# A change to a kernel

A Trainium2 kernel in raw Bass. Each change is traced through the code before it is run; then its result is given, and at the end why.

## The inputs

The reference program's inputs, by name, type and shape:

~~~text
x: float32 [8, 128, 256]
fside_S2_0: float32 [128]
ctx_2048: float32 [8, 128, 256]
L0_attn_Wq: float32 [256, 256]
L0_attn_Wk: float32 [256, 64]
L0_attn_Wv: float32 [256, 64]
L0_attn_Wo: float32 [256, 256]
L0_xattn_k: float32 [16, 256]
L0_ffn_w1: float32 [1024, 256]
L0_ffn_w2: float32 [1024, 256]
L0_ffn_w3: float32 [256, 1024]
~~~

## The kernel

This version passes the check below. Parts that the changes do not touch are left out, as marked.

~~~python
import concourse.bass as bass
import concourse.mybir as mybir
from contextlib import ExitStack
F32 = mybir.dt.float32
BF16 = mybir.dt.bfloat16
F16 = mybir.dt.float16
ALU = mybir.AluOpType
ACT = mybir.ActivationFunctionType
AX = mybir.AxisListType
P = 128
B = 8
C = 256
CK = C // P
NH, NKV, HD = 16, 4, 16
GRP = NH // NKV
QKW = (NH + NKV) * HD
QKVW = QKW + NKV * HD
PARTS = 6
AUG = 6
STK = PARTS * HD + AUG
VP = 3
VA = HD + 1
NV = 5
G, NI = 16, 8
U = 4
FF = 1024
FK = FF // P
QG = 64
QB = 127.0
LN_EPS = 1e-5
Q_EPS = 1e-5
ROUND = 12582912.0
T_COS, T_SIN, T_ID, T_MASK, T_AUG, T_SEL = 0, QKW, 2 * QKW, 2 * QKW + P, 2 * QKW + 2 * P, 2 * QKW + 2 * P + (NH + NKV) * AUG
T_END = T_SEL + NH
def at_step(stage, b, *which):
    if 0 <= b < B:
        stage(b, *which)
def decoder_layer(nc, x, ctx_t, skip, filt, wqkv, wo, w1t, w2t, w3t, table, out):
    with ExitStack() as stack:
        def sb(name, shape, dt=F32):
            return stack.enter_context(nc.sbuf_tensor(name, shape, dt))
        sems = {}
        def sem(name):
            if name not in sems:
                sems[name] = stack.enter_context(nc.semaphore(name))
            return sems[name]
# ... lines 47 to 53 left out
        xs = sb("xs", [P, B, C])
# ... lines 55 to 98 left out
        w3f = sb("w3f", [P, FK, C])
        w1s = sb("w1s", [P, CK, FF], BF16)
        w2s = sb("w2s", [P, CK, FF], BF16)
        w3s = sb("w3s", [P, FK, C], BF16)
        asum = sb("asum", [P, 3])
        sw = sb("sw", [P, 3])
        NX, NF = C // QG, FF // QG
        st3 = sb("st3", [P, 2, 6])
        mv3 = sb("mv3", [P, 2, 2])
        ve3 = sb("ve3", [P, 2])
        rs3 = sb("rs3", [P, 2])
        x3n = raw[:, :, 0:C]
        xam = sb("xam", [P, 2, NX])
        xrc = sb("xrc", [P, 2, NX])
        xsc = sb("xsc", [P, 2, NX])
        xv = rot[:, :, 0:C]
        xq = rest[:, :, 0:C]
        xhi = sb("xhi", [P, 2, CK, P], F16)
        xlo = sb("xlo", [P, 2, CK, P], F16)
        gate = pT[:, :, :].rearrange("p (u h) t -> p u (h t)", u=2)
        hid = pTh[:, :, :, :].rearrange("p u h t -> p (u h t)").bitcast(F32).rearrange("p (u f) -> p u f", u=2)
        hq = kv[:, :, :, :, :, :].rearrange("p u k b i j -> p u (k b i j)")
        hy = z[:, :, :, :, :, :].rearrange("p u k b i j -> p u (k b i j)")
        ham = sb("ham", [P, 2, NF])
        hrc = sb("hrc", [P, 2, NF])
        hsc = sb("hsc", [P, 2, NF])
        hinv = sb("hinv", [P, 2])
        htop = sb("htop", [P, 2])
        hrel = sb("hrel", [P, 2, NF])
        hout = sb("hout", [P, 2])
        hv = sb("hv", [P, 2, FF])
        hhi = sb("hhi", [P, 2, FK, P], F16)
        hlo = sb("hlo", [P, 2, FK, P], F16)
        res = sb("res", [P, 2, C])
        wabs = hhi[:, :, :, :].rearrange("p u k t -> p (u k t)")
        ident = tab[:, T_ID:T_ID + P]
        ring = stack.enter_context(nc.psum_tensor("ring", [P, 4, 512], F32))
        pq = stack.enter_context(nc.psum_tensor("pq", [P, 2 * 512], BF16))
        pt = stack.enter_context(nc.psum_tensor("pt", [P, 512], F32))
        pproj = stack.enter_context(nc.psum_tensor("pproj", [P, 512], F32))
        pacc = stack.enter_context(nc.psum_tensor("pacc", [P, 512], F32))
        pt_bf = pt[:, :].bitcast(BF16)
        block = stack.enter_context(nc.Block())
        def split(t, n):
            return t.rearrange("p (g e) -> p g e", g=n)
        def repeat(t):
            return t[:, :].rearrange("p (o k) -> p o k", o=1).broadcast_to([P, GRP, P])
        def over(t, n):
            return t.rearrange("p (g o) -> p g o", o=1).broadcast_to([P, t.shape[1], n])
        @block.sync
        def _(sp):
            sp.dma_start(xs[:, 0, :], x[0, :, :]).then_inc(sem("x_in0"), 16)
            sp.dma_start(wqkv_s[:, :, :], wqkv.rearrange("(k p) n -> p k n", p=P)).then_inc(sem("wqkv_in"), 16)
            sp.dma_start(xs[:, 1, :], x[1, :, :]).then_inc(sem("x_in1"), 16)
            sp.dma_start(xs[:, 2:B, :], x[2:B, :, :].rearrange("b p c -> p b c")).then_inc(sem("x_in2"), 16)
            sp.dma_start(wo_s[:, :, :], wo.rearrange("(k p) n -> p k n", p=P)).then_inc(sem("wo_in"), 16)
            sp.dma_start(skip_b[:, :], skip.rearrange("(o d) -> o d", o=1).broadcast_to([P, P])).then_inc(sem("skip_in"), 16)
            sp.dma_start(cT[:, :, :, :].rearrange("p k b d -> p k (b d)"),
                         ctx_t.rearrange("(k p) n -> p k n", p=P)).then_inc(sem("ctx_in"), 16)
            for name, w, dst in (("w1_in", w1t, w1f), ("w2_in", w2t, w2f), ("w3_in", w3t, w3f)):
                sp.dma_start(dst[:, :, :], w.rearrange("(k p) n -> p k n", p=P)).then_inc(sem(name), 16)
            for u in range(U):
                sp.dma_start(toep[:, u, :], filt[u, :, :]).then_inc(sem(f"toep_in{u}"), 16)
            with sp.Fori(1, G // U) as n:
                for u in range(U):
                    sp.wait_ge(sem("conv_done"), n * U + (u + 1 - U))
                    src = filt[bass.ds(n * U + u, 1), :, :].rearrange("o p c -> (o p) c")
                    sp.dma_start(toep[:, u, :], src).then_inc(sem(f"toep_in{u}"), 16)
            for b in range(B):
                sp.wait_ge(sem("out_ready"), b + 1)
                sp.dma_start(out[b, :, :], res[:, b % 2, :]).then_inc(sem(f"out_stored{b % 2}"), 16)
            for u in range(2):
                sp.wait_ge(sem(f"out_stored{u}"), 16 * B // 2)
        @block.tensor
        def _(pe):
            mm, tr = nc.tensor.matmul, nc.tensor.transpose
            def t_x(b):
                u = b % 2
                pe.wait_ge(sem("xn_ready"), b + 1)
                if b >= 1:
                    pe.wait_ge(sem("raw_ready"), b)
                if b >= 5:
                    pe.wait_ge(sem("osum_ready"), 2 * (b - 4))
                for k in range(CK):
                    last = tr(pproj[:, k * P:(k + 1) * P], xn[:, u, k * P:(k + 1) * P], ident)
                last.then_inc(sem("xnT_ps"), 1)
            owner = []
            def pt_owner(name, value):
                owner[:] = [(name, value)]
            def pt_free(e):
                for name, value in owner:
                    e.wait_ge(sem(name), value)
            def qkv(b):
                u = b % 2
                pe.wait_ge(sem("xnT_ready"), b + 1)
                if b == 0:
                    pe.wait_ge(sem("wqkv_in"), 16)
                for k in range(CK):
                    last = mm(pproj[:, 0:QKVW], xnT[:, u, k, :], wqkv_s[:, k, :], start=(k == 0), stop=(k == CK - 1))
                last.then_inc(sem("qkv_ps"), 1)
            def t_q(b, r):
                u = b % 2
                if r == 0:
                    pe.wait_ge(sem("k_hi_ready"), 2 * (b + 1))
                    pe.wait_ge(sem("k_mid_ready"), b + 1)
                    pe.wait_ge(sem("low_ready"), 2 * (b + 1))
                if b or r:
                    pe.wait_ge(sem(f"qT_ready{1 - r}"), b + r)
                for i in range(8):
                    last = tr(pq[0:STK, i * P:(i + 1) * P], qk[u][:, 8 * r + i, :], ident_bf[:, :])
                last.then_inc(sem("qT_ps"), 1)
            def t_k(b):
                u = b % 2
                pt_free(pe)
                for g in range(NKV):
                    last = tr(pt_bf[0:STK, g * P:(g + 1) * P], qk[u][:, NH + g, :], ident_bf[:, :])
                last.then_inc(sem("kT_ps"), 1)
                pt_owner("kT_ready", b + 1)
            def scores(b, r):
# ... lines 218 to 224 left out
                for j in range(2):
# ... lines 226 to 228 left out
                    for i in range(GRP):
                        last = mm(bank[:, i * P:(i + 1) * P], qT[0:STK, u, g * GRP + i, :], kT[0:STK, u, g, :],
                                  start=False, stop=(i == GRP - 1))
                last.then_inc(sem("scores_ps"), 1)
            def t_m(b):
                u = b % 2
                pe.wait_ge(sem("nm_ready"), 2 * (b + 1))
                pt_free(pe)
                tr(pt_bf[:, 0:P], nm_parts[:, u, :], ident_bf[:, :]).then_inc(sem("nmT_ps"), 1)
                pt_owner("nmT_ready", b + 1)
            def scores_t(b, r):
# ... lines 240 to 243 left out
                for j in range(2):
# ... lines 245 to 248 left out
                    for i in range(GRP):
                        last = mm(bank[:, i * P:(i + 1) * P], sel_bf[:, g * GRP + i, :], nmT[:, u, :],
                                  start=False, stop=(i == GRP - 1))
                last.then_inc(sem("scoresT_ps"), 1)
            def values(b, r):
                u = b % 2
# ... lines 255 to 264 left out
                for i in range(8):
                    h = 8 * r + i
                    for part in (pTh, pTl):
                        last = mm(bank[:, i * VP * VA:(i + 1) * VP * VA], part[:, u, h, :],
                                  vaug[:, b % NV, h // GRP, :, :].rearrange("p c d -> p (c d)"),
                                  start=(part is pTh), stop=(part is pTl))
                last.then_inc(sem("values_ps"), 1)
            def t_a(b):
                u = b % 2
                pe.wait_ge(sem("at_ready"), b + 1)
                for k in range(CK):
                    last = tr(pacc[:, k * P:(k + 1) * P], at[:, u, k * P:(k + 1) * P], ident)
                last.then_inc(sem("atT_ps"), 1)
            def project(b):
                u = b % 2
                pe.wait_ge(sem("atT_ready"), b + 1)
                if b == 0:
                    pe.wait_ge(sem("wo_in"), 16)
                for k in range(CK):
                    last = mm(pacc[:, 0:C], atT[:, u, k, :], wo_s[:, k, :], start=(k == 0), stop=(k == CK - 1))
                last.then_inc(sem("proj_ps"), 1)
            def t_v(b):
                u = b % 2
                pe.wait_ge(sem("vn_ready"), b + 1)
                pt_free(pe)
                for k in range(CK):
                    last = tr(pt[:, k * P:(k + 1) * P], vn[:, u, k * P:(k + 1) * P], ident)
                last.then_inc(sem("vT_ps"), 1)
                pt_owner("vT_ready", b + 1)
            pe.wait_ge(sem("table_in"), 16)
# ... lines 295 to 311 left out
            def conv(n, u, later):
                pe.wait_ge(sem(f"toep_in{u}"), n * 16 + 16)
                pe.wait_ge(sem("kv_ready"), n * (CK * U) + CK * (u + 1))
                if later:
                    pe.wait_ge(sem("z_ready"), n * (CK * U) + CK * (u - 1))
                kvu = kv[:, u % 2, :, :, :, :].rearrange("p k b i j -> p k (b i j)")
                mm(ring[:, 2 * (u % 2), :], toep[:, u, 0:P], kvu[:, 0, :], start=True, stop=True)
                mm(ring[:, 2 * (u % 2) + 1, :], toep[:, u, P:C], kvu[:, 0, :], start=True, stop=False)
                mm(ring[:, 2 * (u % 2) + 1, :], toep[:, u, 0:P], kvu[:, 1, :], start=False, stop=True)\
                    .then_inc(sem("conv_done"), 1)
            for u in range(U):
# ... lines 323 to 327 left out
            def t_o(b):
# ... lines 329 to 333 left out
                n = 0
                for part in (oT, skc):
                    for k in range(CK):
                        last = mm(pt[:, k * P:(k + 1) * P], part[:, k, b, :], ident, is_transpose=True,
                                  start=(n == 0), stop=(n >= CK), skip_group_check=True)
                        n += 1
                last.then_inc(sem("conv_ps"), 1)
                pt_owner("x3_ready", b + 1)
            def t_xq(b):
                u = b % 2
                pe.wait_ge(sem("xq_ready"), b + 1)
                pt_free(pe)
                for k in range(CK):
                    last = mm(pt[:, k * P:(k + 1) * P], xq[:, u, k * P:(k + 1) * P], ident, is_transpose=True,
                              start=(k == 0), stop=(k == CK - 1))
                last.then_inc(sem("xqT_ps"), 1)
            def less_xhi(b):
                u = b % 2
                pe.wait_ge(sem("xhi_ready"), b + 1)
                mm(pt[:, 0:C], neg_ident_bf[:, :], xhi[:, u, :, :].rearrange("p k t -> p (k t)"), start=False, stop=True,
                   skip_group_check=True)\
                    .then_inc(sem("xlo_ps"), 1)
                pt_owner("xlo_ready", b + 1)
            def up(b):
                u = b % 2
                pe.wait_ge(sem("xlo_ready"), b + 1)
                if b == 0:
                    pe.wait_ge(sem("signs_ready"), 3)
                    pe.wait_ge(sem("z_ready"), G * CK)
                for w, m in ((w1s, 0), (w2s, 1)):
                    if b >= 1:
                        pe.wait_ge(sem(("gate_ready", "hid_ready")[m]), b)
                    for f in range(2):
                        n = 0
                        for part in (xhi, xlo):
                            for k in range(CK):
                                last = mm(ring[:, 2 * m + f, :], part[:, u, k, :], w[:, k, f * 512:(f + 1) * 512],
                                          start=(n == 0), stop=(n == 2 * CK - 1))
                                n += 1
                    last.then_inc(sem(("gate_ps", "up_ps")[m]), 1)
            def t_h(b):
                u = b % 2
                pe.wait_ge(sem("hq_ready"), b + 1)
                if b >= 1:
                    pe.wait_ge(sem("hlo_ready"), 2 * b)
                else:
                    pe.wait_ge(sem("qT_ready1"), B)
                    pe.wait_ge(sem("raw_ready"), B)
                for k in range(FK):
                    bank = (hT0, hT1)[k // 4]
                    last = mm(bank[:, (k % 4) * P:(k % 4 + 1) * P], hq[:, u, k * P:(k + 1) * P], ident,
                              is_transpose=True, start=(k % 4 == 0), stop=(k % 4 == 3))
                    if k % 4 == 3:
                        last.then_inc(sem("hT_ps"), 1)
            def less_hhi(b):
                u = b % 2
                for j in range(2):
                    pe.wait_ge(sem("hhi_ready"), 2 * b + j + 1)
                    mm((hT0, hT1)[j], neg_ident_bf[:, :], hhi[:, u, 4 * j:4 * j + 4, :].rearrange("p k t -> p (k t)"),
                       start=False, stop=True, skip_group_check=True).then_inc(sem("hlo_ps"), 1)
            def down(b):
                u = b % 2
                if b >= 1:
                    pe.wait_ge(sem("out_ready"), b)
                n = 0
                for j in range(2):
                    pe.wait_ge(sem("hlo_ready"), 2 * b + j + 1)
                    for part in (hhi, hlo):
                        for k in range(4 * j, 4 * j + 4):
                            last = mm(pacc[:, 0:C], part[:, u, k, :], w3s[:, k, :], start=(n == 0), stop=(n == 2 * FK - 1))
                            n += 1
                last.then_inc(sem("down_ps"), 1)
            hT0 = pq[:, :].bitcast(F32)
            hT1 = pproj[:, :]
            pe.wait_ge(sem("asum_ready"), 3)
            pe.wait_ge(sem("ones_ready"), 1)
            pe.wait_ge(sem("x2_ready"), B)
            mm(pacc[:, 0:3], mean_ones[:, :], asum[:, :], start=True, stop=True).then_inc(sem("sw_ps"), 1)
            pe.wait_ge(sem("sw_ready"), 1)
            pe.wait_ge(sem("neg_ready"), 1)
            for s in range(-3, B + 1):
                at_step(t_o, s + 3)
                at_step(up, s)
                at_step(t_xq, s + 1)
                at_step(t_h, s - 1)
                at_step(less_xhi, s + 1)
                at_step(less_hhi, s - 1)
                at_step(down, s - 1)
        @block.scalar
        def _(act):
            copy = nc.scalar.copy
            act.dma_start(tab[:, :], table).then_inc(sem("table_in"), 16)
            def e_x(b):
                u = b % 2
                act.wait_ge(sem("xnT_ps"), b + 1)
                if b >= 2:
                    act.wait_ge(sem("qkv_ps"), b - 1)
                copy(xnT[:, u, :, :].rearrange("p k t -> p (k t)"), pproj[:, 0:C]).then_inc(sem("xnT_ready"), 1)
            def e_qkv(b):
                u = b % 2
                act.wait_ge(sem("qkv_ps"), b + 1)
                if b >= 2:
                    act.wait_ge(sem("rot_ready"), b - 1)
                    act.wait_ge(sem("vrest_ready"), b - 1)
                copy(raw[:, u, :], pproj[:, 0:QKVW]).then_inc(sem("raw_ready"), 1)
            def v_hi(b):
                act.wait_ge(sem("raw_ready"), b + 1)
                if b == 0:
                    act.wait_ge(sem("vaug_ones"), 2)
                if b >= NV:
                    act.wait_ge(sem("values_ps"), 2 * (b - NV + 1))
                copy(vaug[:, b % NV, :, 0, 0:HD], split(raw[:, b % 2, QKW:QKVW], NKV)).then_inc(sem("vhi_ready"), 1)
            def v_mid(b):
                act.wait_ge(sem("vrest_ready"), b + 1)
                copy(vaug[:, b % NV, :, 1, 0:HD], vrest[:, b % 2, :, :]).then_inc(sem("vmid_ready"), 1)
            def hi_parts(b):
# ... lines 450 to 453 left out
                if b >= 2:
                    act.wait_ge(sem("kT_ps"), b - 1)
                q = split(rot[:, u, 0:NH * HD], NH)
                k = split(rot[:, u, NH * HD:QKW], NKV)
                dst = qk[u][:, 0:NH, 0:3 * HD].rearrange("p h (s d) -> p h s d", s=3)
                copy(dst, q.rearrange("p h (o d) -> p h o d", o=1).broadcast_to([P, NH, 3, HD])).then_inc(sem("hi_ready"), 1)
# ... lines 460 to 463 left out
            def mids(b):
                u = b % 2
                act.wait_ge(sem("rest_ready"), b + 1)
                q = split(rest[:, u, 0:NH * HD], NH)
                k = split(rest[:, u, NH * HD:QKW], NKV)
                dst = qk[u][:, 0:NH, 3 * HD:5 * HD].rearrange("p h (s d) -> p h s d", s=2)
                copy(dst, q.rearrange("p h (o d) -> p h o d", o=1).broadcast_to([P, NH, 2, HD]))\
                    .then_inc(sem("mid_ready"), 1)
                kd = qk[u][:, NH:NH + NKV, :]
                copy(kd[:, :, HD:2 * HD], k).then_inc(sem("mid_ready"), 1)
                copy(kd[:, :, 4 * HD:5 * HD], k).then_inc(sem("k_mid_ready"), 1)
            def e_k(b):
                u = b % 2
                act.wait_ge(sem("kT_ps"), b + 1)
                if b >= 2:
                    act.wait_ge(sem("scoresT_ps"), 2 * (b - 1))
                copy(kT[0:STK, u, :, :].rearrange("p g t -> p (g t)"), pt_bf[0:STK, 0:NKV * P]).then_inc(sem("kT_ready"), 1)
            def e_q(b):
                u = b % 2
                act.wait_ge(sem("qT_ps"), 2 * b + 2)
                if b >= 2:
                    act.wait_ge(sem("scoresT_ps"), 2 * (b - 1))
                copy(qT[0:STK, u, 8:NH, :].rearrange("p h t -> p (h t)"), pq[0:STK, :]).then_inc(sem("qT_ready1"), 1)
            def e_m(b):
                u = b % 2
                act.wait_ge(sem("nmT_ps"), b + 1)
                if b >= 2:
                    act.wait_ge(sem("scoresT_ps"), 2 * (b - 1))
                copy(nmT[:, u, :], pt_bf[:, 0:P]).then_inc(sem("nmT_ready"), 1)
            def exps(b, r):
                u = b % 2
                act.wait_ge(sem("scoresT_ps"), 2 * b + r + 1)
                if b >= 2:
                    act.wait_ge(sem("values_ps"), 2 * (b - 2) + r + 1)
                src = ring[:, 2 * r:2 * r + 2, :].rearrange("p g t -> p (g t)")
                nc.scalar.activation(pTh[:, u, 8 * r:8 * r + 8, :].rearrange("p h t -> p (h t)"), src, ACT.Exp)\
                    .then_inc(sem("ph_ready"), 1)
                if b >= 1:
                    act.wait_ge(sem("pl_ready"), 2 * (b - 1) + r + 1)
                nc.scalar.activation(pT[:, 8 * r:8 * r + 8, :].rearrange("p h t -> p (h t)"), src, ACT.Exp)\
                    .then_inc(sem("exp_done"), 1)
            def e_a(b):
                u = b % 2
                act.wait_ge(sem("atT_ps"), b + 1)
                if b >= 2:
                    act.wait_ge(sem("proj_ps"), b - 1)
                copy(atT[:, u, :, :].rearrange("p k t -> p (k t)"), pacc[:, 0:C]).then_inc(sem("atT_ready"), 1)
            def e_v(b):
                act.wait_ge(sem("vT_ps"), b + 1)
                copy(vT[:, :, b, :], pt[:, 0:C].rearrange("p (k t) -> p k t", k=CK)).then_inc(sem("vT_ready"), 1)
            for s in range(-3, B + 2):
# ... lines 515 to 526 left out
                at_step(e_v, s - 2)
            for n, (name, src, dst) in enumerate((("w1_in", w1f, w1s), ("w2_in", w2f, w2s), ("w3_in", w3f, w3s))):
                act.wait_ge(sem(name), 16)
                if n:
# ... lines 531 to 533 left out
                nc.scalar.activation(dst[:, :, :].rearrange("p k n -> p (k n)"), flat, ACT.Sign).then_inc(sem("signs_ready"), 1)
            def e_xq(b):
                u = b % 2
                act.wait_ge(sem("xqT_ps"), b + 1)
                if b >= 2:
                    act.wait_ge(sem("up_ps"), b - 1)
                copy(xhi[:, u, :, :].rearrange("p k t -> p (k t)"), pt[:, 0:C]).then_inc(sem("xhi_ready"), 1)
            def silu(b):
                u = b % 2
                act.wait_ge(sem("gate_ps"), b + 1)
                if b == 0:
                    act.wait_ge(sem("sw_ready"), 1)
                if b >= 2:
                    act.wait_ge(sem("hid_ready"), b - 1)
                nc.scalar.activation(gate[:, u, :], ring[:, 0:2, :].rearrange("p g t -> p (g t)"), ACT.Silu,
                                     scale=sw[:, 0:1]).then_inc(sem("gate_ready"), 1)
            def round_h(b):
                u = b % 2
                act.wait_ge(sem("hclip_ready"), b + 1)
                if b >= 2:
                    act.wait_ge(sem("hq_ready"), b - 1)
                nc.scalar.activation(hy[:, u, :], hv[:, u, :], ACT.Copy, bias=ROUND).then_inc(sem("hround_ready"), 1)
            def e_h(b, j):
                u = b % 2
                act.wait_ge(sem("hT_ps"), 2 * b + j + 1)
                if b >= 2:
                    act.wait_ge(sem("down_ps"), b - 1)
                src = (pq[:, :].bitcast(F32), pproj[:, :])[j]
                copy(hhi[:, u, 4 * j:4 * j + 4, :].rearrange("p k t -> p (k t)"), src).then_inc(sem("hhi_ready"), 1)
            def low_x(b):
                u = b % 2
                act.wait_ge(sem("xlo_ps"), b + 1)
                copy(xlo[:, u, :, :].rearrange("p k t -> p (k t)"), pt[:, 0:C]).then_inc(sem("xlo_ready"), 1)
            def low_h(b, j):
                u = b % 2
                act.wait_ge(sem("hlo_ps"), 2 * b + j + 1)
                src = (pq[:, :].bitcast(F32), pproj[:, :])[j]
                copy(hlo[:, u, 4 * j:4 * j + 4, :].rearrange("p k t -> p (k t)"), src).then_inc(sem("hlo_ready"), 1)
            for s in range(-3, B + 1):
                at_step(round_h, s - 1)
                at_step(silu, s)
                at_step(e_xq, s + 1)
                at_step(e_h, s - 1, 0)
                at_step(low_x, s + 1)
                at_step(e_h, s - 1, 1)
                at_step(low_h, s - 1, 0)
                at_step(low_h, s - 1, 1)
        @block.vector
        def _(v):
            V = nc.vector
            tt, ts = V.tensor_tensor, V.tensor_scalar
            def wait(name, value):
                v.wait_ge(sem(name), value)
            def stats1(b):
                wait(f"x_in{min(b, 2)}", 16)
                V.bn_stats(st1[:, b, :], xs[:, b, :]).then_inc(sem("st1_ready"), 1)
                wait("st1_ready", b + 1)
                V.bn_aggr(mv1[:, b, :], st1[:, b, :]).then_inc(sem("mv1_ready"), 1)
                wait("mv1_ready", b + 1)
                ts(ve1[:, b:b + 1], mv1[:, b, 1:2], LN_EPS, None, ALU.add).then_inc(sem("ve1_ready"), 1)
            def norm1(b):
                u = b % 2
                wait("rs1_ready", b + 1)
                if b >= 2:
                    wait("xnT_ps", b - 1)
                ts(xn[:, u, :], xs[:, b, :], mv1[:, b, 0:1], rs1[:, b:b + 1], ALU.subtract, ALU.mult)\
                    .then_inc(sem("xn_ready"), 1)
            def rope(b):
                u = b % 2
                wait("cos_terms", b + 1)
                wait("sin_terms", 2 * (b + 1))
                if b >= 2:
                    wait("hi_ready", 2 * (b - 1))
                    wait("k_hi_ready", 2 * (b - 1))
                tt(rot[:, u, :], rot_a[:, :], rot_b[:, :], ALU.add).then_inc(sem("rot_ready"), 1)
            def rests(b):
                u = b % 2
                wait("hi_ready", 2 * (b + 1))
                tt(split(rest[:, u, :], NH + NKV), split(rot[:, u, :], NH + NKV), qk[u][:, :, 0:HD], ALU.subtract)\
                    .then_inc(sem("rest_ready"), 1)
            def lows(b):
                u = b % 2
                wait("mid_ready", 2 * (b + 1))
                r = split(rest[:, u, :], NH + NKV)
                tt(qk[u][:, 0:NH, 5 * HD:6 * HD], r[:, 0:NH, :], qk[u][:, 0:NH, 3 * HD:4 * HD], ALU.subtract)\
                    .then_inc(sem("low_ready"), 1)
                tt(qk[u][:, NH:NH + NKV, 2 * HD:3 * HD], r[:, NH:NH + NKV, :], qk[u][:, NH:NH + NKV, HD:2 * HD],
                   ALU.subtract).then_inc(sem("low_ready"), 1)
            def e_q(b):
                u = b % 2
                wait("qT_ps", 2 * b + 1)
                if b >= 2:
                    wait("scoresT_ps", 2 * (b - 1))
                V.tensor_copy(qT[0:STK, u, 0:8, :].rearrange("p h t -> p (h t)"), pq[0:STK, :])\
                    .then_inc(sem("qT_ready0"), 1)
            def maxima(b, r):
# ... lines 630 to 644 left out
                wait("nm_ready", 2 * b + 1)
                tt(nm_parts[:, u, NH:2 * NH], nmax[:, u, :], nm_parts[:, u, 0:NH], ALU.subtract).then_inc(sem("nm_ready"), 1)
            def normalise(b):
                u = b % 2
                for r in range(2):
                    wait("values_ps", 2 * b + r + 1)
                    V.tensor_reduce(osum[:, u, 8 * r:8 * r + 8, :],
                                    (pacc, pproj)[r][:, 0:8 * VP * VA].rearrange("p (h c d) -> p h d c", h=8, c=VP),
                                    AX.X, ALU.add).then_inc(sem("osum_ready"), 1)
                wait("osum_ready", 2 * (b + 1))
                V.reciprocal(rl[:, u, :], osum[:, u, :, HD]).then_inc(sem("rl_ready"), 1)
                wait("rl_ready", b + 1)
                if b >= 2:
                    wait("atT_ps", b - 1)
                tt(split(at[:, u, :], NH), osum[:, u, :, 0:HD], over(rl[:, u, :], HD), ALU.mult).then_inc(sem("at_ready"), 1)
            def residual2(b):
                u = b % 2
                wait("proj_ps", b + 1)
                tt(xs[:, b, :], pacc[:, 0:C], xs[:, b, :], ALU.add).then_inc(sem("x2_ready"), 1)
                wait("x2_ready", b + 1)
                V.bn_stats(st2[:, u, :], xs[:, b, :]).then_inc(sem("st2_ready"), 1)
                wait("st2_ready", b + 1)
                V.bn_aggr(mv2[:, u, :], st2[:, u, :]).then_inc(sem("mv2_ready"), 1)
                wait("mv2_ready", b + 1)
                ts(ve2[:, u:u + 1], mv2[:, u, 1:2], LN_EPS, None, ALU.add).then_inc(sem("ve2_ready"), 1)
            def norm2(b):
                u = b % 2
                wait("rs2_ready", b + 1)
                if b >= 2:
                    wait("vT_ps", b - 1)
                ts(vn[:, u, :], xs[:, b, :], mv2[:, u, 0:1], rs2[:, u:u + 1], ALU.subtract, ALU.mult)\
                    .then_inc(sem("vn_ready"), 1)
# ... lines 677 to 685 left out
            V.tensor_copy(mask_bf[:, :], tab[:, T_MASK:T_MASK + P]).then_inc(sem("consts_ready"), 1)
            V.tensor_copy(sel_bf[:, :, :], over(tab[:, T_SEL:T_SEL + NH], P)).then_inc(sem("consts_ready"), 1)
            ts(neg_ident_bf[:, :], ident, -1.0, None, ALU.mult).then_inc(sem("neg_ready"), 1)
            for s in range(-3, B + 2):
                at_step(maxima, s, 0)
# ... lines 691 to 705 left out
            def gate_and_sum(n, u, later):
                chans = bass.ds(n * (U * NI) + u * NI, NI)
                wait("conv_done", n * U + (u + 1))
                for k in range(CK):
                    y = ring[:, 2 * (u % 2) + k, :].rearrange("p (b i j) -> p b i j", b=B, i=NI)
                    ci = cT[:, k, :, chans].rearrange("p b (i o) -> p b i o", o=1).broadcast_to([P, B, NI, NI])
                    tt(z[:, u % 2, k, :, :, :], y, ci, ALU.mult).then_inc(sem("z_ready"), 1)
                wait("z_ready", n * (CK * U) + CK * (u + 1))
                for k in range(CK):
                    V.tensor_reduce(oT[:, k, :, chans], z[:, u % 2, k, :, :, :].rearrange("p b i j -> p b j i"),
                                    AX.X, ALU.add).then_inc(sem("oT_ready"), 1)
            for u in range(U):
                gate_and_sum(0, u, u >= 2)
# ... lines 719 to 721 left out
            wait("sw_ps", 1)
            V.tensor_copy(sw[:, :], pacc[:, 0:3]).then_inc(sem("sw_ready"), 1)
            def residual3(b):
                u = b % 2
                wait("conv_ps", b + 1)
                tt(xs[:, b, :], pt[:, 0:C], xs[:, b, :], ALU.add).then_inc(sem("x3_ready"), 1)
                wait("x3_ready", b + 1)
                V.bn_stats(st3[:, u, :], xs[:, b, :]).then_inc(sem("st3_ready"), 1)
                wait("st3_ready", b + 1)
                V.bn_aggr(mv3[:, u, :], st3[:, u, :]).then_inc(sem("mv3_ready"), 1)
                wait("mv3_ready", b + 1)
                ts(ve3[:, u:u + 1], mv3[:, u, 1:2], LN_EPS, None, ALU.add).then_inc(sem("ve3_ready"), 1)
            def norm3(b):
                u = b % 2
                wait("rs3_ready", b + 1)
                ts(x3n[:, u, :], xs[:, b, :], mv3[:, u, 0:1], rs3[:, u:u + 1], ALU.subtract, ALU.mult)\
                    .then_inc(sem("x3n_ready"), 1)
                wait("x3n_ready", b + 1)
                if b >= 2:
                    wait("xq_ready", b - 1)
                scales(xam, xrc, xsc, x3n, NX, "x", b)
            def scales(am, rc, sc, src, groups, name, b):
                u = b % 2
                V.tensor_reduce(am[:, u, :], split(src[:, u, :], groups), AX.X, ALU.max, apply_absolute_value=True)\
                    .then_inc(sem(name + "_amax"), 1)
                wait(name + "_amax", b + 1)
                ts(sc[:, u, :], am[:, u, :], Q_EPS, 1.0 / QB, ALU.max, ALU.mult).then_inc(sem(name + "_sc"), 1)
                wait(name + "_sc", b + 1)
                V.reciprocal(rc[:, u, :], sc[:, u, :]).then_inc(sem(name + "_rc"), 1)
            def hidden(b):
                u = b % 2
                wait("up_ps", b + 1)
                wait("gate_ready", b + 1)
                if b >= 2:
                    wait("hscaled", b - 1)
                V.scalar_tensor_tensor(hid[:, u, :], ring[:, 2:4, :].rearrange("p g t -> p (g t)"), sw[:, 1:2],
                                       gate[:, u, :], ALU.mult, ALU.mult).then_inc(sem("hid_ready"), 1)
                wait("hid_ready", b + 1)
                scales(ham, hrc, hsc, hid, NF, "h", b)
                V.tensor_reduce(htop[:, u:u + 1], hsc[:, u, :], AX.X, ALU.max).then_inc(sem("htop_ready"), 1)
                wait("h_rc", b + 1)
                V.tensor_reduce(hinv[:, u:u + 1], hrc[:, u, :], AX.X, ALU.min).then_inc(sem("hinv_ready"), 1)
            def round_x(b):
                u = b % 2
                wait("xscaled", b + 1)
                ts(xv[:, u, :], xv[:, u, :], QB, -QB, ALU.min, ALU.max).then_inc(sem("xclipped"), 1)
                wait("xclipped", b + 1)
                ts(xv[:, u, :], xv[:, u, :], ROUND, ROUND, ALU.add, ALU.subtract).then_inc(sem("xround_ready"), 1)
            def clip_h(b):
                u = b % 2
                wait("hscaled", b + 1)
                ts(hv[:, u, :], hv[:, u, :], QB, -QB, ALU.min, ALU.max).then_inc(sem("hclip_ready"), 1)
            def dequant_h(b):
                u = b % 2
                wait("hround_ready", b + 1)
                wait("hrel_ready", b + 1)
                if b >= 2:
                    wait("hT_ps", 2 * (b - 1))
                V.scalar_tensor_tensor(split(hq[:, u, :], NF), split(hy[:, u, :], NF), ROUND, over(hrel[:, u, :], QG),
                                       ALU.subtract, ALU.mult).then_inc(sem("hq_ready"), 1)
            def result(b):
                u = b % 2
                wait("down_ps", b + 1)
                wait("hout_ready", b + 1)
                if b >= 2:
                    wait(f"out_stored{u}", 16 * (b // 2))
                V.scalar_tensor_tensor(res[:, u, :], pacc[:, 0:C], hout[:, u:u + 1], xs[:, b, :], ALU.mult, ALU.add)\
                    .then_inc(sem("out_ready"), 1)
            wait("sw_ready", 1)
            for s in range(-3, B + 1):
                at_step(residual3, s + 3)
                at_step(clip_h, s - 1)
                at_step(norm3, s + 2)
                at_step(dequant_h, s - 1)
                at_step(hidden, s)
                at_step(round_x, s + 2)
                at_step(result, s - 1)
        @block.gpsimd
        def _(gp):
            Q = nc.gpsimd
            Q.memset(half_neg[:, :], -0.5).then_inc(sem("half_ready"), 1)
            Q.memset(nm_parts[:, :, :], 0.0).then_inc(sem("nm_zeroed"), 1)
            Q.memset(mean_ones[:, :], 1.0 / (C * FF)).then_inc(sem("ones_ready"), 1)
            Q.memset(vaug[:, :, :, :, :], 0.0).then_inc(sem("vaug_ones"), 1)
            gp.wait_ge(sem("vaug_ones"), 1)
            Q.memset(vaug[:, :, :, 0, HD:VA], 1.0).then_inc(sem("vaug_ones"), 1)
            gp.wait_ge(sem("half_ready"), 1)
            def rsqrt1(b):
                gp.wait_ge(sem("ve1_ready"), b + 1)
                Q.tensor_tensor(rs1[:, b:b + 1], ve1[:, b:b + 1], half_neg[:, 0:1], ALU.pow).then_inc(sem("rs1_ready"), 1)
            def v_rest(b):
                gp.wait_ge(sem("vhi_ready"), b + 1)
                if b >= 2:
                    gp.wait_ge(sem("vlow_ready"), b - 1)
                Q.tensor_tensor(vrest[:, b % 2, :, :], split(raw[:, b % 2, QKW:QKVW], NKV), vaug[:, b % NV, :, 0, 0:HD],
                                ALU.subtract).then_inc(sem("vrest_ready"), 1)
            def v_low(b):
                gp.wait_ge(sem("vmid_ready"), b + 1)
                Q.tensor_tensor(vaug[:, b % NV, :, 2, 0:HD], vrest[:, b % 2, :, :], vaug[:, b % NV, :, 1, 0:HD],
                                ALU.subtract).then_inc(sem("vlow_ready"), 1)
            def p_low(b, r):
                u = b % 2
                gp.wait_ge(sem("exp_done"), 2 * b + r + 1)
                if b >= 2:
                    gp.wait_ge(sem("values_ps"), 2 * (b - 2) + r + 1)
                heads = slice(8 * r, 8 * r + 8)
                Q.tensor_tensor(pTl[:, u, heads, :], pT[:, heads, :], pTh[:, u, heads, :], ALU.subtract)\
                    .then_inc(sem("pl_ready"), 1)
            def terms(b):
# ... lines 831 to 834 left out
                if b >= 1:
                    gp.wait_ge(sem("rot_ready"), b)
                Q.tensor_tensor(rot_a[:, :], raw[:, u, 0:QKW], tab[:, T_COS:T_COS + QKW], ALU.mult)\
                    .then_inc(sem("cos_terms"), 1)
                rv = raw[:, u, 0:QKW].rearrange("p (h s d) -> p h s d", s=2, d=HD // 2)
                tv = tab[:, T_SIN:T_SIN + QKW].rearrange("p (h s d) -> p h s d", s=2, d=HD // 2)
                ov = rot_b[:, :].rearrange("p (h s d) -> p h s d", s=2, d=HD // 2)
                for s in range(2):
                    Q.tensor_tensor(ov[:, :, s, :], rv[:, :, 1 - s, :], tv[:, :, s, :], ALU.mult)\
                        .then_inc(sem("sin_terms"), 1)
            def skip_sum(b):
                if b == 0:
                    gp.wait_ge(sem("ctx_in"), 16)
                    gp.wait_ge(sem("skip_in"), 16)
                Q.tensor_tensor(skc[:, :, b, :], cT[:, :, b, :],
                                skip_b[:, :].rearrange("p (o d) -> p o d", o=1).broadcast_to([P, CK, P]),
                                ALU.mult).then_inc(sem("skc_ready"), 1)
                gp.wait_ge(sem("vT_ready"), b + 1)
                gp.wait_ge(sem("skc_ready"), b + 1)
                Q.tensor_tensor(skc[:, :, b, :], skc[:, :, b, :], vT[:, :, b, :], ALU.mult).then_inc(sem("skv_ready"), 1)
            def rsqrt2(b):
                u = b % 2
                gp.wait_ge(sem("ve2_ready"), b + 1)
                if b >= 2:
                    gp.wait_ge(sem("vn_ready"), b - 1)
                Q.tensor_tensor(rs2[:, u:u + 1], ve2[:, u:u + 1], half_neg[:, 0:1], ALU.pow).then_inc(sem("rs2_ready"), 1)
# ... lines 861 to 871 left out
            def outer(n, u, later):
# ... lines 873 to 875 left out
                for k in range(CK):
                    vi = vT[:, k, :, ch].rearrange("p b (i o) -> p b i o", o=1).broadcast_to([P, B, NI, NI])
                    cj = cT[:, k, :, ch].rearrange("p b (o j) -> p b o j", o=1).broadcast_to([P, B, NI, NI])
                    Q.tensor_tensor(kv[:, u % 2, k, :, :, :], vi, cj, ALU.mult).then_inc(sem("kv_ready"), 1)
                if not later and u == 0:
                    gp.wait_ge(sem("wsk_ready"), CK)
                for k in range(CK):
                    Q.tensor_tensor(skc[:, k, :, ch], cT[:, k, :, ch],
                                    wsk[:, k, :, bass.ds(n * U + u, 1)].broadcast_to([P, B, NI]), ALU.mult)\
                        .then_inc(sem("skip_ready"), 1)
            for u in range(U):
# ... lines 887 to 890 left out
            def rsqrt3(b):
                u = b % 2
                gp.wait_ge(sem("ve3_ready"), b + 1)
                if b >= 2:
                    gp.wait_ge(sem("x3n_ready"), b - 1)
                Q.tensor_tensor(rs3[:, u:u + 1], ve3[:, u:u + 1], half_neg[:, 0:1], ALU.pow).then_inc(sem("rs3_ready"), 1)
            def scale_h(b):
                u = b % 2
                gp.wait_ge(sem("h_rc"), b + 1)
                if b >= 2:
                    gp.wait_ge(sem("hround_ready"), b - 1)
                Q.tensor_tensor(split(hv[:, u, :], NF), split(hid[:, u, :], NF), over(hrc[:, u, :], QG), ALU.mult)\
                    .then_inc(sem("hscaled"), 1)
            def scale_x(b):
                u = b % 2
                gp.wait_ge(sem("x_rc"), b + 1)
                if b >= 2:
                    gp.wait_ge(sem("xq_ready"), b - 1)
                Q.tensor_tensor(split(xv[:, u, :], NX), split(x3n[:, u, :], NX), over(xrc[:, u, :], QG), ALU.mult)\
                    .then_inc(sem("xscaled"), 1)
            def dequant_x(b):
                u = b % 2
                gp.wait_ge(sem("xround_ready"), b + 1)
                if b >= 2:
                    gp.wait_ge(sem("xqT_ps"), b - 1)
                Q.tensor_tensor(split(xq[:, u, :], NX), split(xv[:, u, :], NX), over(xsc[:, u, :], QG), ALU.mult)\
                    .then_inc(sem("xq_ready"), 1)
            def relative_h(b):
                u = b % 2
                gp.wait_ge(sem("hinv_ready"), b + 1)
                gp.wait_ge(sem("htop_ready"), b + 1)
                if b >= 2:
                    gp.wait_ge(sem("hq_ready"), b - 1)
                    gp.wait_ge(sem("out_ready"), b - 1)
                Q.tensor_tensor(hrel[:, u, :], hsc[:, u, :], hinv[:, u:u + 1].broadcast_to([P, NF]), ALU.mult)\
                    .then_inc(sem("hrel_ready"), 1)
                Q.tensor_tensor(hout[:, u:u + 1], htop[:, u:u + 1], sw[:, 2:3], ALU.mult).then_inc(sem("hout_ready"), 1)
            for s in range(-3, B + 1):
                at_step(rsqrt3, s + 3)
                at_step(scale_x, s + 2)
                at_step(scale_h, s)
                at_step(relative_h, s)
                at_step(dequant_x, s + 2)
def _tables(np):
    half = HD // 2
    theta = (np.float32(1.0) / np.power(np.float32(10000.0), np.arange(half, dtype=np.float32) / np.float32(half))).astype(np.float32)
    freq = np.outer(np.arange(P, dtype=np.float32), theta).astype(np.float32)
    cos, sin = np.cos(freq).astype(np.float32), np.sin(freq).astype(np.float32)
    t = np.zeros((P, T_END), np.float32)
    for h in range(NH + NKV):
        f = np.float32(HD ** -0.5 if h < NH else 1.0)
        c = T_COS + h * HD
        t[:, c:c + half], t[:, c + half:c + HD] = cos * f, cos * f
        c = T_SIN + h * HD
        t[:, c:c + half], t[:, c + half:c + HD] = -sin * f, sin * f
    t[:, T_ID:T_ID + P] = np.eye(P, dtype=np.float32)
    pos = np.arange(P)
    t[:, T_MASK:T_MASK + P] = np.where(pos[None, :] > pos[:, None], np.float32(-2.0 ** 100), np.float32(0.0))
    def parts(a):
        out, rest = [], a.astype(np.float32)
        for _ in range(3):
            bits = rest.view(np.uint32)
            hi = ((bits + np.uint32(0x7FFF) + ((bits >> np.uint32(16)) & np.uint32(1))) & np.uint32(0xFFFF0000)).view(np.float32)
            out.append(hi)
            rest = (rest - hi).astype(np.float32)
        return out
# ... lines 957 to 969 left out
def kernel(x, fside_S2_0, ctx_2048, L0_attn_Wq, L0_attn_Wk, L0_attn_Wv, L0_attn_Wo, L0_xattn_k,
# ... lines 971 to 988 left out
    aps = {n: nc.dram_tensor(n, a.shape, F32, kind="ExternalInput").ap() for n, a in arrays.items()}
    out = nc.dram_tensor("out", (B, P, C), F32, kind="ExternalOutput").ap()
# ... lines 991 to 994 left out
~~~

## The check

Each version is built for the chip and then run in the instruction-level simulator with its race detector on. The run must end, and the outputs must be finite and agree with the reference within bounds. A version can fail by a data race, a semaphore race, a deadlock, NaN or inf, wrong values, a read of memory that it has not written, or a refusal by the build. The simulator fills memory that was never written with NaN and refuses most reads of bytes that still belong to an earlier tile.

## Change 1, to the kernel above

~~~diff
--- before.py
+++ after.py
@@ -125,7 +125,7 @@
         hinv = sb("hinv", [P, 2])
         htop = sb("htop", [P, 2])
         hrel = sb("hrel", [P, 2, NF])
-        hout = sb("hout", [P, 2])
+        hout = sb("hout", [P, B])
         hv = sb("hv", [P, 2, FF])
         hhi = sb("hhi", [P, 2, FK, P], F16)
         hlo = sb("hlo", [P, 2, FK, P], F16)
@@ -354,23 +354,23 @@
                    skip_group_check=True)\
                     .then_inc(sem("xlo_ps"), 1)
                 pt_owner("xlo_ready", b + 1)
-            def up(b):
+            def up(b, m):
                 u = b % 2
                 pe.wait_ge(sem("xlo_ready"), b + 1)
                 if b == 0:
                     pe.wait_ge(sem("signs_ready"), 3)
                     pe.wait_ge(sem("z_ready"), G * CK)
-                for w, m in ((w1s, 0), (w2s, 1)):
-                    if b >= 1:
-                        pe.wait_ge(sem(("gate_ready", "hid_ready")[m]), b)
-                    for f in range(2):
-                        n = 0
-                        for part in (xhi, xlo):
-                            for k in range(CK):
-                                last = mm(ring[:, 2 * m + f, :], part[:, u, k, :], w[:, k, f * 512:(f + 1) * 512],
-                                          start=(n == 0), stop=(n == 2 * CK - 1))
-                                n += 1
-                    last.then_inc(sem(("gate_ps", "up_ps")[m]), 1)
+                else:
+                    pe.wait_ge(sem(("gate_ready", "hid_ready")[m]), b)
+                w = (w1s, w2s)[m]
+                for f in range(2):
+                    n = 0
+                    for part in (xhi, xlo):
+                        for k in range(CK):
+                            last = mm(ring[:, 2 * m + f, :], part[:, u, k, :], w[:, k, f * 512:(f + 1) * 512],
+                                      start=(n == 0), stop=(n == 2 * CK - 1))
+                            n += 1
+                last.then_inc(sem(("gate_ps", "up_ps")[m]), 1)
             def t_h(b):
                 u = b % 2
                 pe.wait_ge(sem("hq_ready"), b + 1)
@@ -411,14 +411,15 @@
             mm(pacc[:, 0:3], mean_ones[:, :], asum[:, :], start=True, stop=True).then_inc(sem("sw_ps"), 1)
             pe.wait_ge(sem("sw_ready"), 1)
             pe.wait_ge(sem("neg_ready"), 1)
-            for s in range(-3, B + 1):
+            for s in range(-3, B + 2):
+                at_step(up, s, 0)
+                at_step(t_h, s - 2)
+                at_step(t_xq, s + 1)
+                at_step(up, s, 1)
+                at_step(less_hhi, s - 2)
+                at_step(less_xhi, s + 1)
                 at_step(t_o, s + 3)
-                at_step(up, s)
-                at_step(t_xq, s + 1)
-                at_step(t_h, s - 1)
-                at_step(less_xhi, s + 1)
-                at_step(less_hhi, s - 1)
-                at_step(down, s - 1)
+                at_step(down, s - 2)
         @block.scalar
         def _(act):
             copy = nc.scalar.copy
@@ -552,7 +553,11 @@
                 act.wait_ge(sem("hclip_ready"), b + 1)
                 if b >= 2:
                     act.wait_ge(sem("hq_ready"), b - 1)
-                nc.scalar.activation(hy[:, u, :], hv[:, u, :], ACT.Copy, bias=ROUND).then_inc(sem("hround_ready"), 1)
+                nc.scalar.activation(hy[:, u, :], hv[:, u, :], ACT.Copy, bias=ROUND).then_inc(sem("hround_up"), 1)
+            def unround_h(b):
+                u = b % 2
+                act.wait_ge(sem("hround_up"), b + 1)
+                nc.scalar.activation(hy[:, u, :], hy[:, u, :], ACT.Copy, bias=-ROUND).then_inc(sem("hround_ready"), 1)
             def e_h(b, j):
                 u = b % 2
                 act.wait_ge(sem("hT_ps"), 2 * b + j + 1)
@@ -569,15 +574,16 @@
                 act.wait_ge(sem("hlo_ps"), 2 * b + j + 1)
                 src = (pq[:, :].bitcast(F32), pproj[:, :])[j]
                 copy(hlo[:, u, 4 * j:4 * j + 4, :].rearrange("p k t -> p (k t)"), src).then_inc(sem("hlo_ready"), 1)
-            for s in range(-3, B + 1):
+            for s in range(-3, B + 2):
+                at_step(silu, s)
+                at_step(e_h, s - 2, 0)
+                at_step(e_h, s - 2, 1)
+                at_step(e_xq, s + 1)
                 at_step(round_h, s - 1)
-                at_step(silu, s)
-                at_step(e_xq, s + 1)
-                at_step(e_h, s - 1, 0)
+                at_step(low_h, s - 2, 0)
+                at_step(low_h, s - 2, 1)
                 at_step(low_x, s + 1)
-                at_step(e_h, s - 1, 1)
-                at_step(low_h, s - 1, 0)
-                at_step(low_h, s - 1, 1)
+                at_step(unround_h, s - 1)
         @block.vector
         def _(v):
             V = nc.vector
@@ -771,31 +777,22 @@
                 u = b % 2
                 wait("hscaled", b + 1)
                 ts(hv[:, u, :], hv[:, u, :], QB, -QB, ALU.min, ALU.max).then_inc(sem("hclip_ready"), 1)
-            def dequant_h(b):
-                u = b % 2
-                wait("hround_ready", b + 1)
-                wait("hrel_ready", b + 1)
-                if b >= 2:
-                    wait("hT_ps", 2 * (b - 1))
-                V.scalar_tensor_tensor(split(hq[:, u, :], NF), split(hy[:, u, :], NF), ROUND, over(hrel[:, u, :], QG),
-                                       ALU.subtract, ALU.mult).then_inc(sem("hq_ready"), 1)
             def result(b):
                 u = b % 2
                 wait("down_ps", b + 1)
                 wait("hout_ready", b + 1)
                 if b >= 2:
                     wait(f"out_stored{u}", 16 * (b // 2))
-                V.scalar_tensor_tensor(res[:, u, :], pacc[:, 0:C], hout[:, u:u + 1], xs[:, b, :], ALU.mult, ALU.add)\
+                V.scalar_tensor_tensor(res[:, u, :], pacc[:, 0:C], hout[:, b:b + 1], xs[:, b, :], ALU.mult, ALU.add)\
                     .then_inc(sem("out_ready"), 1)
             wait("sw_ready", 1)
-            for s in range(-3, B + 1):
+            for s in range(-3, B + 2):
+                at_step(clip_h, s - 1)
                 at_step(residual3, s + 3)
-                at_step(clip_h, s - 1)
                 at_step(norm3, s + 2)
-                at_step(dequant_h, s - 1)
                 at_step(hidden, s)
                 at_step(round_x, s + 2)
-                at_step(result, s - 1)
+                at_step(result, s - 2)
         @block.gpsimd
         def _(gp):
             Q = nc.gpsimd
@@ -921,13 +918,21 @@
                 gp.wait_ge(sem("htop_ready"), b + 1)
                 if b >= 2:
                     gp.wait_ge(sem("hq_ready"), b - 1)
-                    gp.wait_ge(sem("out_ready"), b - 1)
                 Q.tensor_tensor(hrel[:, u, :], hsc[:, u, :], hinv[:, u:u + 1].broadcast_to([P, NF]), ALU.mult)\
                     .then_inc(sem("hrel_ready"), 1)
-                Q.tensor_tensor(hout[:, u:u + 1], htop[:, u:u + 1], sw[:, 2:3], ALU.mult).then_inc(sem("hout_ready"), 1)
+                Q.tensor_tensor(hout[:, b:b + 1], htop[:, u:u + 1], sw[:, 2:3], ALU.mult).then_inc(sem("hout_ready"), 1)
+            def dequant_h(b):
+                u = b % 2
+                gp.wait_ge(sem("hround_ready"), b + 1)
+                gp.wait_ge(sem("hrel_ready"), b + 1)
+                if b >= 2:
+                    gp.wait_ge(sem("hT_ps"), 2 * (b - 1))
+                Q.tensor_tensor(split(hq[:, u, :], NF), split(hy[:, u, :], NF), over(hrel[:, u, :], QG), ALU.mult)\
+                    .then_inc(sem("hq_ready"), 1)
             for s in range(-3, B + 1):
                 at_step(rsqrt3, s + 3)
                 at_step(scale_x, s + 2)
+                at_step(dequant_h, s - 1)
                 at_step(scale_h, s)
                 at_step(relative_h, s)
                 at_step(dequant_x, s + 2)
~~~

### Trace

1. Hunks in order.
- `hout` grows from `[P, 2]` to `[P, B]`, 24 bytes more per partition.
- `up(b)` becomes `up(b, m)`: m=0 writes ring banks 0-1 and increments `gate_ps`, m=1 writes banks 2-3 and increments `up_ps`.
- The PE loop is reordered over s=-3..9. `t_h`, `less_hhi` and `down` move to s-2, and `t_o` comes after `less_xhi`.
- ACT: `round_h` increments the new `hround_up`. `unround_h` rewrites `hy` in place and increments `hround_ready`. The ACT loop is reordered.
- DVE: `dequant_h` goes, with its waits on `hround_ready`, `hrel_ready` and `hT_ps`. `result` moves to s-2 and reads `hout[:, b:b+1]`.
- Pool: `relative_h` loses the `out_ready` wait, `hout` is indexed by b, and `dequant_h` is added at s-1.

2. `hout`. Each column b is written once by `relative_h(b)` and read by `result(b)` after `wait("hout_ready", b + 1)`. No column is reused, so the removed `out_ready` wait protected nothing that still exists. Closed.

3. `up`. For b=0 both calls wait `signs_ready` 3 and `z_ready` G*CK=32. For b=3, m=0 waits `gate_ready` 3, so `silu(2)` has read banks 0-1; m=1 waits `hid_ready` 3, so `hidden(2)` has read banks 2-3. Each bank still gets start at n=0 and stop at n=3. Does splitting expose `xhi`? `e_xq(b)` waits `up_ps` b-1, raised by `up(b-2, 1)`, which follows `up(b-2, 0)` on PE. The Trainium skill's TensorE page has matmuls completing in program order, so both readers are finished.

4. Bank `pt`. s=-3: `t_o(0)`. s=-2: `t_o(1)`. s=-1: `t_xq(0)` uses owner `x3_ready` 2, then `less_xhi(0)` waits `xhi_ready` 1 and sets owner `xlo_ready` 1, then `t_o(2)`. The start of `t_o` is partly left out. The printed owner list carries `xlo_ready` 1 to it, and its use there is not visible. Between `t_xq` and `less_xhi` only `up(b, 1)` runs, on ring banks, so the accumulating subtraction finds its own transpose's bits. At s=0 `t_xq(1)` waits `x3_ready` 3, after `residual3(2)` has read. Closed as far as printed.

5. Banks `pq` and `pproj`. `t_h(3)` waits `hlo_ready` 6, so `low_h(2, 0)` and `low_h(2, 1)` are done. `less_hhi(3)` waits `hhi_ready` 7 and then 8, after each ACT read. `low_h(3, 0)` reads `pq` while `less_hhi(3)` may write `pproj`: different tensors and banks. `e_h(3, 0)` waits `down_ps` 2, so `down(1)` has finished with slot 1 of `hhi` and `hlo`. `down(3)` waits `out_ready` 3 before restarting `pacc`. `down(0)` follows the `sw_ready` wait, after the copy out of `pacc`. Closed.

6. Rounding. `hy = hv + ROUND`, then `wait_ge(sem("hround_up"), b + 1)`, then `hy + (-ROUND)` in place. The wait covers the same-engine read after write. The values are clipped to ±127, so the fp32 subtraction is exact and gives the rounded integer. Pool's product with `hrel` is then what the old fused operation produced. Slot reuse: `round_h(b)` waits `hq_ready` b-1, so Pool has read `hy` of b-2. `scale_h(b)` waits `hround_ready` b-1, which now comes after `unround_h(b-2)`, later than the `hv` read. Closed.

7. New Pool write to `hq`, an alias of `kv`. All operands are in SBUF, and the broadcast form matches `scale_h`. For b=0, are the convolution reads of `kv` finished? The chain is: conv matmuls, PE `up_ps` 1, `hidden(0)`, `h_rc`, `scale_h(0)`, `clip_h(0)`, ACT, `hround_ready` 1, Pool. PE completes in order, so yes. For b=5, `hT_ps` 8 means `t_h(3)` has read slot 1. The `hq` write is waited for by `t_h` through `hq_ready`. `hrel[u]` is rewritten by `relative_h(b)` after `hq_ready` b-1. Closed.

8. What did the waits removed from DVE cover? `hidden(4)` rewrites `hsc`, `htop` and `hinv` slot 0, which `relative_h(2)` reads. Before, DVE waited `hrel_ready` 3 in `dequant_h(2)` and `hout_ready` 3 in `result(2)`, both at step 3. Now `result(2)` is at step 4, after `hidden(4)`. Is the overwrite free? At step 4 DVE first runs `clip_h(3)`, `wait("hscaled", 4)`, raised by `scale_h(3)` in Pool step 3. Pool's order is `relative_h(2)` (step 2), `dequant_h(2)` (step 3, waits `hrel_ready` 3), `scale_h(3)`. So the reads of `hsc` and `hinv` are explicitly ordered by semaphores.

9. `htop` is different. It is read by the `hout` instruction, whose `hout_ready` Pool never waits on. The order rests on Pool's queue: `scale_h(3)` comes later than that instruction. The GPSIMD page says that each core begins the next instruction only when its share of the last one is done, and that an instruction completes only when all eight cores have. Completion of `scale_h(3)` therefore implies the `htop` read is over on every core. The page's warning concerns reading another core's partitions, and here every operand stays in its own. `hscaled` 4 covers the overwrite on the chip; a checker that ignored queue order would see it as open.

10. Deadlock, with a middle step s=4.
- PE: `up(4, 0)` needs `silu(3)`; `t_h(2)` needs Pool `dequant_h(2)`, step 3; `t_xq(5)` needs `dequant_x(5)`, Pool step 3; `up(4, 1)` needs `hidden(3)`, DVE step 3.
- ACT: `silu(4)`, `e_h(2)` and `e_xq(5)` need only those PE results. `round_h(3)` needs `clip_h(3)`, first in DVE step 4, which needs Pool step 3's `scale_h(3)`. Then come `low_h(2)`, `low_x(5)` and `unround_h(3)`.
- PE `t_o(7)` follows `low_x(5)`; DVE `residual3(7)` follows it; Pool `rsqrt3(7)` next, then `scale_x(6)`, whose `x_rc` comes from `norm3(6)`, using Pool step 3's `rsqrt3(6)`. Then `dequant_h(3)` with `hround_ready` 4.
- DVE `hidden(4)` needs `up_ps` 5; `round_x(6)` needs `scale_x(6)`; `result(2)` needs `down(2)`, last on PE.
Every edge points backwards or to an earlier place in step 4. No cycle.

11. Ends. Pool stops at s=8 with `dequant_h(7)`. PE, ACT and DVE reach s=9 for `t_h(7)`, `e_h(7)`, `low_h(7)`, `down(7)`, `result(7)`. `unround_h(7)` is at s=8. SP's wait for `out_ready` 8 is met. First steps: `relative_h(0)` at s=0 precedes `dequant_h(0)` at s=1. `hround_up` has one producer and one waiter.

12. Weighing. No printed line yields a fault. The riskiest access is `hidden(b)` overwriting `htop[:, u]` after `relative_h(b-2)`; `wait("hscaled", b)` in `clip_h(b-1)`, with Pool's order, closes it. The version is expected to pass, with some residual risk of a race at that place.

Verdict before the run: it passes the check (chance of passing: 85 in 100).

### Result

The version passed the check.

## Why change 1 passed

A near version failed with a data race:

~~~text
RaceCondition: Single-core race (core 0)
READ(hrel) without proper synchronization with prior op WRITE(hrel) which is Pool instruction #212, but this READ is only synchronized with Pool instructions through #211.
Prior Instruction I-3754 :  PL TensorTensor wait:S[hq_ready]>=5 out=[dt.float32@hrel_set:[[32, 128], [1, 16]]] in=[dt.float32@hsc_set:[[32, 128], [1, 16]], dt.float32@hinv_set:[[2, 128], [0, 16]]] op=AluOpType.mult  update:S[hrel_ready]++1
[cut]
~~~

From that version to this one:

~~~diff
--- before.py
+++ after.py
@@ -925,4 +925,5 @@
                 u = b % 2
                 gp.wait_ge(sem("hround_ready"), b + 1)
+                gp.wait_ge(sem("hrel_ready"), b + 1)
                 if b >= 2:
                     gp.wait_ge(sem("hT_ps"), 2 * (b - 1))
~~~

`dequant_h` moved from DVE to Pool, where its operand `hrel` is also written. The easiest thing to lose was the wait between two instructions of one engine. `gp.wait_ge(sem("hrel_ready"), b + 1)` orders the write in `relative_h(b)` before the read.

The near version lacks only that line. Its message names the write that waits `S[hq_ready]>=5`. As `relative_h` waits `hq_ready` b-1, that is `relative_h(6)`, so the reader is likely `dequant_h(6)`. The rule comes from the message: between two such Pool instructions, Pool's own program order alone does not count as synchronization.

"Only synchronized with Pool instructions through #211" fits the remaining wait. `hround_ready` 7 leads back through `round_h(6)` and `clip_h(6)` to `scale_h(6)`, which stands just before `relative_h(6)`.

Earlier batches likely escaped by accident. For b=5, `unround_h(5)` follows `e_xq(7)` on ACT. That leads back to `dequant_x(7)`, which comes after `relative_h(5)` on Pool. For b=6 there is no `dequant_x(8)`.

On the chip the read and write use the same partitions from start 0. The GPSIMD page warns about partitions that a different core wrote. The near version's effect there is not run.

The trace in hindsight. The forecast was right, but the deciding wait appears only in passing in step 8 ("waits `hrel_ready` 3"). Step 7 closes the rewrite of `hrel`, not the same-engine read, and step 12 ranks `htop` as riskiest.

Step 4 is false: "only `up(b, 1)` runs". `less_hhi` also stands between `t_xq` and `less_xhi`, on `pq` and `pproj`.

Step 10 is false: "need only those PE results". `silu(4)` also waits `hid_ready` 3, from `hidden(2)` on DVE.

Step 4, and the `t_o` edge in step 10, leaned on the partly left-out `t_o`. The pass settles step 9's doubt about `htop` for the checker only.

To carry over. When an operation moves onto the engine that produces one of its operands, check that a wait or an explicit drain still covers that operand's write, most plainly a wait on that operand's own semaphore. Test the last batches too, where indirect chains through other stages end.
